# A change to a kernel

A Trainium2 kernel in raw Bass. Each change is traced through the code before it is run; then its result is given, and at the end why.

## The inputs

The reference program's inputs, by name, type and shape:

~~~text
L0_attn_hidden_states: float32 [2, 1024, 256]
L0_attn_Wq: float32 [2048, 256]
L0_attn_Wk: float32 [512, 256]
L0_attn_Wv: float32 [512, 256]
L0_attn_Wo: float32 [256, 2048]
L0_ffn_gate_w: float32 [64, 256]
L0_ffn_w_gate_up: float32 [64, 352, 256]
L0_ffn_w_down: float32 [64, 256, 176]
L0_ffn_ws_gate_up: float32 [704, 256]
L0_ffn_ws_down: float32 [256, 352]
~~~

## The kernel

This version passes the check below. Parts that the changes do not touch are left out, as marked.

~~~python
from contextlib import ExitStack
import numpy as np
import concourse.bass as bass
from concourse import mybir
F32 = mybir.dt.float32
F32R = mybir.dt.float32r
BF16 = mybir.dt.bfloat16
I32 = mybir.dt.int32
U32 = mybir.dt.uint32
ALU = mybir.AluOpType
ACT = mybir.ActivationFunctionType
AX = mybir.AxisListType
P = 128
B, S, H = 2, 1024, 256
T = B * S
HK = H // P
NH, NKV, HD = 16, 4, 128
GROUP = NH // NKV
HALF = S // 2
TILES = T // P
BT = S // P
WCOLS = (GROUP + 2) * HD
# ... lines 23 to 37 stand in the diff
MASKED = -1.0e30
KV_ROUND = 2
ROUNDS = B * NKV // KV_ROUND
# ... lines 41 to 83 left out
def attention(nc, dram, resid, consts):
    with ExitStack() as ctx:
        def sb(name, shape, dt=F32):
            return ctx.enter_context(nc.sbuf_tensor(name, shape, dt))
        def sem(name):
            return ctx.enter_context(nc.semaphore(name))
# ... lines 90 to 92 left out
        x_hi, x_lo = sb("x_hi", [P, HK, S], F32R), sb("x_lo", [P, HK, S], F32R)
# ... lines 94 to 101 left out
        turned = pair_of("turned", [P, HALF], F32)
# ... lines 103 to 106 left out
        empty = sb("empty", [P, ROW])
# ... lines 108 to 110 left out
        pt_ps = [ctx.enter_context(nc.psum_tensor(f"pt{i}", [P, 512], F32)) for i in range(2)]
        o_ps = ctx.enter_context(nc.psum_tensor("o_ps", [P, 512], F32))
        proj_ps = ctx.enter_context(nc.psum_tensor("proj_ps", [P, 512], F32))
        tables_in, resid_in = sem("tables_in"), sem("resid_in")
        x_in, w_in, wo_in, empty_out = sem("x_in"), sem("w_in"), sem("wo_in"), sem("empty_out")
        consts_made, const_step = sem("consts_made"), sem("const_step")
        x_hi_made, x_split = sem("x_hi_made"), sem("x_split")
# ... lines 118 to 142 left out
        def _(sp):
            sp.dma_start(cos[:], dram["cos"]).then_inc(tables_in, 16)
            sp.dma_start(sin[:], dram["sin"]).then_inc(tables_in, 16)
            def body(k, first, last):
# ... lines 147 to 150 left out
                for n in range(FIRST, FIRST + STEPS):
                    i = at(SPLIT_X, n)
                    if runs(i, SPLITS, first, last):
                        sp.wait_ge(x_split, now(k, SPLITS, i))
                        sp.dma_start(x_raw[:], dram["xT"][bass.ds(batch_of(k + i // SPLITS), 1), i % 2]
                                     .rearrange("o p k t -> (o p) k t")).then_inc(x_in, 16)
# ... lines 157 to 165 left out
                                     .rearrange("o p h c -> (o p) h c")).then_inc(wo_in, 16)
                    if first and n == FIRST + STEPS - 1:
                        sp.dma_start(resid[:], dram["x"].rearrange("(i p) c -> p i c", p=P)).then_inc(resid_in, 16)
# ... lines 169 to 175 stand in the diff
            sp.wait_ge(resid_in, 16)
        @block.gpsimd
        def _(pool):
            pool.sem_inc(x_split, SPLITS)
            pool.sem_inc(w_split, SPLITS)
            pool.sem_inc(wo_split, SPLITS)
            for s in (sin_made, turn_made, turn_split):
                pool.sem_inc(s, len(ROPES))
            pool.memset(ident[:], 0.0).then_inc(const_step, 1)
            pool.memset(causal[:], 0.0).then_inc(const_step, 1)
            pool.memset(empty[:], 0.0).then_inc(const_step, 1)
# ... lines 187 to 368 left out
        def _(pe):
# ... lines 370 to 381 left out
            def body(k, first, last):
# ... lines 383 to 428 left out
                for n in range(FIRST, FIRST + STEPS):
# ... lines 430 to 456 left out
                    if runs(j, PAIRS, first, last):
# ... lines 458 to 463 left out
                        for t in (range(count // 2) if n % 2 == 0 else range(count // 2, count)):
                            q0 = P if t == count - 1 else 0
                            qs = slice(q0, 2 * P)
                            mm = products(o_ps[:, qs], (v_hi[u][:, t, :], v_lo[u][:, t, :]),
                                          (pt_hi[j % 2][:, t, qs], pt_lo[j % 2][:, t, qs]), t == 0, t == count - 1)
                        if n % 2 == 1:
                            mm.then_inc(o_summed, 1)
                    use = fill_at(n)
# ... lines 472 to 477 stand in the diff
            return ctx.enter_context(nc.sbuf_tensor(name, shape, dt))
        def sem(name):
            return ctx.enter_context(nc.semaphore(name))
# ... lines 481 to 487 stand in the diff
        top_id = sb("top_id", [P, TILES, 8])
        shifted, exp_all = sb("shifted", [P, TILES, E]), sb("exp_all", [P, TILES, E])
        exp_top = sb("exp_top", [P, TILES, TOPK])
# ... lines 491 to 494 left out
        before, ones = sb("before", [P, P], BF16), sb("ones", [P, P], BF16)
        counts, counts_int = sb("counts", [P, E]), sb("counts_int", [P, E], I32)
        blocks, blocks_to, first_row = sb("blocks", [P, E]), sb("blocks_to", [P, E]), sb("first_row", [P, E])
        one_row = sb("one_row", [P, E])
        slot_of = sb("slot_of", [P, TILES, E])
# ... lines 500 to 513 stand in the diff
        moments_made, deviation_made, normed = sem("moments_made"), sem("deviation_made"), sem("normed")
        xt_turned, xt_made, logits_made = sem("xt_turned"), sem("xt_made"), sem("logits_made")
# ... lines 516 to 541 stand in the diff
            pool.memset(ones[:], 1.0).then_inc(const_step, 1)
            pool.memset(one_row[:], 1.0).then_inc(const_step, 1)
            pool.memset(goes_with[:], 1.0).then_inc(const_step, 1)
# ... lines 545 to 551 left out
            pool.iota(goes_with[:, :, :, 0], [[P, TILES], [T, WAYS]], base=0, channel_multiplier=1,
                      allow_small_or_imprecise_dtypes=True).then_inc(const_step, 1)
# ... lines 554 to 586 stand in the diff
            def then(ins):
                steps[0] += 1
                ins.then_inc(dve_step, 1)
                dve.wait_ge(dve_step, steps[0])
# ... lines 591 to 596 left out
            dve.tensor_scalar(deviation[:], moments[:, :, 1], EPS_LN, None, ALU.add).then_inc(moments_made, 1)
            dve.wait_ge(deviation_made, 1)
# ... lines 599 to 611 left out
            dve.tensor_tensor(exp_top[:], top[:, :, 0:TOPK], top[:, :, 0:1].broadcast_to([P, TILES, TOPK]),
                              ALU.subtract).then_inc(shifted_made, 1)
            dve.wait_ge(shifted_made, 1)
# ... lines 615 to 623 left out
            dve.sem_inc(mask_made, 1)
            dve.wait_ge(places_made, 1)
            then(dve.tensor_scalar(counts[:], counts_ps[:, 0:E], float(BLK - 1), None, ALU.add))
# ... lines 627 to 633 stand in the diff
            then(dve.tensor_tensor(slot_of[:], places_ps[:].rearrange("p (i e) -> p i e", e=E),
                                   first_row[:].unsqueeze(1).broadcast_to([P, TILES, E]), ALU.add))
# ... lines 636 to 638 left out
            dve.tensor_copy(slots_int[:], slots[:]).then_inc(slots_made, 1)
            dve.wait_ge(exps_made, 2)
            dve.tensor_reduce(sum_all[:], exp_all[:], AX.X, ALU.add)
            then(dve.tensor_reduce(sum_top[:], exp_top[:], AX.X, ALU.add))
            then(dve.scalar_tensor_tensor(out=sum_top[:], in0=sum_all[:], scalar=EPS_TOPK, in1=sum_top[:],
                                          op0=ALU.mult, op1=ALU.add))
# ... lines 645 to 665 stand in the diff
                    pe.wait_ge(xt_made, i - 1)
                for k in range(HK):
                    mm = nc.tensor.transpose(xt_ps[i % 2][:, k * P:(k + 1) * P], resid[:, i, k * P:(k + 1) * P], ident[:])
                mm.then_inc(xt_turned, 1)
            turn(0)
            for i in range(TILES):
                if i + 1 < TILES:
# ... lines 673 to 679 stand in the diff
            pe.wait_ge(consts_set, 1)
            picks = mask[:, (TOPK - 1) % 2]
            for i in range(TILES):
                mm = nc.tensor.matmul(counts_ps[:, 0:E], ones[:], picks[:, i, :], start=(i == 0), stop=(i == TILES - 1))
            mm.then_inc(places_made, 1)
            for i in range(TILES):
                out = places_ps[:, i * E:(i + 1) * E]
                mm = nc.tensor.matmul(out, before[:], picks[:, i, :], start=True, stop=(i == 0))
# ... lines 688 to 724 stand in the diff
        parts_in = [sem(f"parts_in{i}") for i in range(RING)]
        parts_used, dve_step = sem("parts_used"), sem("dve_step2")
        variance_made, deviation_made, normed, out_done = sem("variance_made"), sem("deviation_made"), sem("normed2"), sem("out_done")
        block = ctx.enter_context(nc.Block())
# ... lines 729 to 772 stand in the diff
                    pool.indirect_dma_start(
# ... lines 774 to 914 stand in the diff
    angle = np.concatenate([angle, angle], axis=-1).T
    sin = np.sin(angle) * HD ** -0.25
# ... lines 917 to 920 left out
        resid = ctx.enter_context(nc.sbuf_tensor("resid", [P, TILES, H], F32))
        consts = {"ident": ctx.enter_context(nc.sbuf_tensor("ident", [P, P], F32)),
                  "table": ctx.enter_context(nc.sbuf_tensor("table", [1, P + 1], I32))}
# ... lines 924 to 926 left out
def kernel(**inputs):
    import concourse.bacc as bacc
    from concourse.bass_utils import run_bass_kernel_spmd
    def given(name):
        return np.asarray(inputs[f"L0_{name}"])
    x = given("attn_hidden_states").reshape(T, H)
    cos, sin = rope_tables()
    qkv = np.concatenate([given("attn_Wq").reshape(NKV, GROUP * HD, H), given("attn_Wk").reshape(NKV, HD, H),
                          given("attn_Wv").reshape(NKV, HD, H)], axis=1)
    shared_up = given("ffn_ws_gate_up").reshape(2, SHARED, FFN, H).transpose(1, 0, 2, 3).reshape(SHARED, 2 * FFN, H)
# ... lines 937 to 944 stand in the diff
        "cos": cos, "sin": sin,
# ... lines 946 to 952 stand in the diff
    nc = bacc.Bacc("TRN2", target_bir_lowering=False, num_devices=1)
    dram = {k[3:]: nc.dram_tensor(k, v.shape, F32, kind="ExternalInput").ap() for k, v in arrays.items()}
# ... lines 955 to 961 stand in the diff
    return got.results[0]["out"]
~~~

## The check

Each version is built for the chip and then run in the instruction-level simulator with its race detector on. The run must end, and the outputs must be finite and agree with the reference within bounds. A version can fail by a data race, a semaphore race, a deadlock, NaN or inf, wrong values, a read of memory that it has not written, or a refusal by the build. The simulator fills memory that was never written with NaN and refuses most reads of bytes that still belong to an earlier tile.

## Change 1, to the kernel above

~~~diff
--- before.py
+++ after.py
@@ -23,15 +23,17 @@
 EPS_LN = 1e-5
 E, TOPK, FFN = 64, 6, 176
 SHARED = 2
-WAYS = TOPK + SHARED
+WAYS = TOPK
 TAIL = FFN - P
 UP_AT = 64
 GCOLS = 2 * P + UP_AT + TAIL
 BLK = 256
 SUB = BLK // P
-SHARED_BLOCKS = SHARED * T // BLK
-MAX_BLOCKS = SHARED_BLOCKS + T * TOPK // BLK + E - 1
-ROWS = (MAX_BLOCKS + 1) * BLK
+UNITS = SHARED * T // BLK
+MAX_BLOCKS = T * TOPK // BLK + E - 1
+LIST_BLOCKS = MAX_BLOCKS + 3
+ROWS = LIST_BLOCKS * BLK
+EMPTY_ROWS = 8
 ROW = H + 2
 SKIP = 1.0e6
 EPS_TOPK = 1e-20
@@ -169,7 +171,7 @@
                         sp.wait_ge(consts_made, 2)
                     if not first and n % 8 == 0:
                         sp.dma_start(dram["empty"][bass.ds(k * 8 + (n // 8 - 1), 1)].rearrange("o p r c -> (o p) r c"),
-                                     empty[:].unsqueeze(1).broadcast_to([P, 7, ROW])).then_inc(empty_out, 16)
+                                     empty[0:LIST_BLOCKS, :].unsqueeze(1).broadcast_to([LIST_BLOCKS, EMPTY_ROWS, ROW])).then_inc(empty_out, 16)
             run_rounds(sp, body)
             sp.wait_ge(empty_out, 16 * 8 * ROUNDS)
             sp.wait_ge(tables_in, 32)
@@ -472,6 +474,8 @@
                     if use and runs(use[1], per(use[0]), first, last):
                         fill(n, *use)
             run_rounds(pe, body)
+def done(n, back=0):
+    return n + 4 - back
 def routing(nc, dram, resid, consts):
     with ExitStack() as ctx:
         def sb(name, shape, dt=F32):
@@ -481,7 +485,7 @@
         ident = consts["ident"]
         stats, moments = sb("stats", [P, TILES, 6]), sb("moments", [P, TILES, 2])
         deviation, inv_dev = sb("deviation", [P, TILES]), sb("inv_dev", [P, TILES])
-        xt = sb("xt", [P, 2, HK, P])
+        xt = sb("xt", [P, HK, T])
         gate = sb("gate", [P, HK, E])
         logits = sb("logits", [P, TILES, E])
         top, top_at = sb("top", [P, TILES, 8]), sb("top_at", [P, TILES, 8], U32)
@@ -500,14 +504,20 @@
         product = sb("product", [P, TILES, E])
         slots, slots_int = sb("slots", [P, TILES, TOPK]), sb("slots_int", [P, TILES, TOPK], I32)
         goes_with = sb("goes_with", [P, TILES, WAYS, 2])
-        rows = sb("rows", [P, 2, WAYS, ROW])
+        rows = sb("rows", [P, TILES, WAYS, ROW])
         block_id = sb("block_id", [P, 1])
-        started, owner, owner_int = sb("started", [P, E]), sb("owner", [P, 2]), sb("owner_int", [P, 1], I32)
-        pairs, pairs_int = sb("pairs", [P, 1]), sb("pairs_int", [P, 1], I32)
+        started, owner, owner_int = sb("started", [P, E]), sb("owner", [P, 1]), sb("owner_int", [P, 1], I32)
+        triples, triples_int = sb("triples", [P, 1]), sb("triples_int", [P, 1], I32)
+        up_w, down_w = sb("shared_up", [P, SHARED, HK, GCOLS]), sb("shared_down", [P, SHARED, 2, H])
+        silu = [sb(f"shared_silu{i}", [P, 2, BLK]) for i in range(2)]
+        hidden = [sb(f"shared_hidden{i}", [P, 2, BLK]) for i in range(4)]
         logits_ps = ctx.enter_context(nc.psum_tensor("logits_ps", [P, TILES * E], F32))
         places_ps = ctx.enter_context(nc.psum_tensor("places_ps", [P, TILES * E], F32))
         xt_ps = [ctx.enter_context(nc.psum_tensor(f"xt_ps{i}", [P, 512], F32)) for i in range(2)]
         counts_ps = ctx.enter_context(nc.psum_tensor("counts_ps", [P, 512], F32))
+        gate_up_ps = [logits_ps[:, 512 * i:512 * (i + 1)] for i in range(2)]
+        tail_ps = xt_ps
+        y_ps = [places_ps[:, 512 * i:512 * (i + 1)] for i in range(2)]
         gate_in, table_out, table_in = sem("gate_in"), sem("table_out"), sem("table_in")
         consts_set, const_step, iotas = sem("consts_set"), sem("const_step"), sem("iotas")
         dve_step = sem("dve_step")
@@ -516,26 +526,23 @@
         shifted_made, exps_made = sem("shifted_made"), sem("exps_made")
         mask_made, places_made = sem("mask_made"), sem("places_made")
         slots_made, weights_made, table_made = sem("slots_made"), sem("weights_made"), sem("table_made")
-        rows_filled, rows_ready = sem("rows_filled"), sem("rows_ready")
-        sent = [sem(f"sent{i}") for i in range(2)]
-        shared_sent = [sem(f"shared_sent{i}") for i in range(2)]
+        rows_filled, rows_ready, sent = sem("rows_filled"), sem("rows_ready"), sem("sent")
+        shared_in = sem("shared_in")
+        gated, silu_made, hidden_made = sem("shared_gated"), sem("shared_silu_made"), sem("shared_hidden_made")
+        downed, added = sem("shared_downed"), sem("shared_added")
         block = ctx.enter_context(nc.Block())
-        shared_rows = dram["rows"][0:SHARED * T, :].rearrange("(s i p) c -> i s p c", s=SHARED, p=P)
         @block.sync
         def _(sp):
             sp.dma_start(gate[:], dram["gate"]).then_inc(gate_in, 16)
+            sp.dma_start(up_w[:], dram["shared_up"]).then_inc(shared_in, 16)
+            sp.dma_start(down_w[:, :, 0, :], dram["shared_down"]).then_inc(shared_in, 16)
+            sp.dma_start(down_w[0:TAIL, :, 1, :], dram["shared_down_tail"]).then_inc(shared_in, 16)
             sp.wait_ge(table_made, 1)
             sp.dma_start(dram["table"][0:P, :], owner_int[:]).then_inc(table_out, 16)
-            sp.dma_start(dram["table"][P:P + 1, :], pairs_int[0:1, :]).then_inc(table_out, 16)
+            sp.dma_start(dram["table"][P:P + 1, :], triples_int[0:1, :]).then_inc(table_out, 16)
             sp.wait_ge(table_out, 32)
             sp.dma_start(consts["table"][:], dram["table"].rearrange("r c -> c r")).then_inc(table_in, 16)
-            for i in range(TILES):
-                sp.wait_ge(rows_ready, i + 1)
-                for s in range(SHARED):
-                    sp.dma_start(shared_rows[i, s], rows[:, i % 2, TOPK + s, :]).then_inc(shared_sent[i % 2], 16)
             sp.wait_ge(table_in, 16)
-            for i in range(2):
-                sp.wait_ge(shared_sent[i], 16 * SHARED * TILES // 2)
         @block.gpsimd
         def _(pool):
             pool.memset(before[:], 1.0).then_inc(const_step, 1)
@@ -554,33 +561,37 @@
             pool.wait_ge(const_step, 8)
             pool.sem_inc(consts_set, 1)
             pool.wait_ge(slots_made, 1)
+            pool.wait_ge(rows_ready, 1)
             for i in range(TILES):
-                pool.wait_ge(rows_ready, i + 1)
                 for j in range(TOPK):
                     pool.indirect_dma_start(
                         out=dram["rows"], out_offset=bass.IndirectOffsetOnAxis(ap=slots_int[:, i, j:j + 1], axis=0),
-                        in_=rows[:, i % 2, j, :], in_offset=None, bounds_check=ROWS - 1,
-                        oob_is_err=False).then_inc(sent[i % 2], 16)
-            for i in range(2):
-                pool.wait_ge(sent[i], 16 * TOPK * TILES // 2)
+                        in_=rows[:, i, j, :], in_offset=None, bounds_check=ROWS - 1,
+                        oob_is_err=False).then_inc(sent, 16)
+            pool.wait_ge(sent, 16 * TOPK * TILES)
         @block.scalar
         def _(act):
             act.wait_ge(moments_made, 1)
             act.activation(deviation[:], deviation[:], ACT.Sqrt).then_inc(deviation_made, 1)
             for i in range(TILES):
                 act.wait_ge(xt_turned, i + 1)
-                if i >= 2:
-                    act.wait_ge(logits_made, i - 1)
-                act.activation(xt[:, i % 2].rearrange("p k t -> p (k t)"), xt_ps[i % 2][:, 0:H], ACT.Copy).then_inc(xt_made, 1)
-            act.wait_ge(shifted_made, 1)
-            act.activation(exp_all[:], shifted[:], ACT.Exp).then_inc(exps_made, 1)
-            act.activation(exp_top[:], exp_top[:], ACT.Exp).then_inc(exps_made, 1)
+                act.activation(xt[:, :, i * P:(i + 1) * P], xt_ps[i % 2][:, 0:H].rearrange("p (k t) -> p k t", k=HK),
+                               ACT.Copy).then_inc(xt_made, 1)
             for i in range(TILES):
-                if i >= 2:
-                    act.wait_ge(sent[i % 2], 16 * TOPK * (i // 2))
-                    act.wait_ge(shared_sent[i % 2], 16 * SHARED * (i // 2))
-                act.activation(rows[:, i % 2, :, 0:H], resid[:, i, :].unsqueeze(1).broadcast_to([P, WAYS, H]),
+                act.activation(rows[:, i, :, 0:H], resid[:, i, :].unsqueeze(1).broadcast_to([P, WAYS, H]),
                                ACT.Copy).then_inc(rows_filled, 1)
+                if i == TILES // 2:
+                    act.wait_ge(shifted_made, 1)
+                    act.activation(exp_all[:], shifted[:], ACT.Exp).then_inc(exps_made, 1)
+                    act.activation(exp_top[:], exp_top[:], ACT.Exp).then_inc(exps_made, 1)
+            act.sem_inc(silu_made, 3)
+            with act.Fori(0, UNITS // 4) as q:
+                for u in range(4):
+                    n = 4 * q + u
+                    act.wait_ge(gated, done(n))
+                    act.wait_ge(hidden_made, done(n, 2))
+                    nc.scalar.activation(silu[u % 2][:, 0, :], gate_up_ps[u % 2][:, 0:BLK], ACT.Silu)
+                    nc.scalar.activation(silu[u % 2][0:TAIL, 1, :], tail_ps[u % 2][0:TAIL, 0:BLK], ACT.Silu).then_inc(silu_made, 1)
         @block.vector
         def _(dve):
             steps = [0]
@@ -627,7 +638,7 @@
             then(dve.tensor_copy(counts_int[:], counts[:]))
             then(dve.tensor_scalar(counts_int[:], counts_int[:], BLK.bit_length() - 1, None, ALU.logical_shift_right))
             then(dve.tensor_copy(blocks[:], counts_int[:]))
-            then(dve.tensor_tensor_scan(blocks_to[:], one_row[:], blocks[:], float(SHARED_BLOCKS), ALU.mult, ALU.add))
+            then(dve.tensor_tensor_scan(blocks_to[:], one_row[:], blocks[:], 0.0, ALU.mult, ALU.add))
             then(dve.tensor_tensor(started[:], blocks_to[:], blocks[:], ALU.subtract))
             then(dve.tensor_scalar(first_row[:], started[:], float(BLK), None, ALU.mult))
             dve.wait_ge(places_made, 2)
@@ -645,21 +656,46 @@
             then(dve.reciprocal(sum_top[:], sum_top[:]))
             then(dve.tensor_tensor(goes_with[:, :, 0:TOPK, 1], exp_top[:],
                                    sum_top[:].unsqueeze(2).broadcast_to([P, TILES, TOPK]), ALU.mult))
-            for i in range(TILES):
-                dve.wait_ge(rows_filled, i + 1)
-                dve.tensor_copy(rows[:, i % 2, :, H:ROW], goes_with[:, i]).then_inc(rows_ready, 1)
-                if i == 0:
-                    then(dve.tensor_scalar(started[:], started[:], block_id[:], None, ALU.is_le))
-                    then(dve.tensor_reduce(owner[:, 0:1], started[:], AX.X, ALU.add))
-                    then(dve.tensor_scalar(owner[:, 1:2], block_id[:], float(SHARED_BLOCKS // SHARED), None, ALU.is_ge))
-                    then(dve.tensor_tensor(owner[:, 0:1], owner[:, 0:1], owner[:, 1:2], ALU.add))
-                    then(dve.tensor_copy(owner_int[:], owner[:, 0:1]))
-                    then(dve.tensor_copy(pairs_int[:], blocks_to[:, E - 1:E]))
-                    dve.tensor_scalar(pairs_int[:], pairs_int[:], 1, None,
-                                      ALU.logical_shift_right).then_inc(table_made, 1)
+            dve.wait_ge(rows_filled, TILES)
+            dve.tensor_copy(rows[:, :, :, H:ROW], goes_with[:]).then_inc(rows_ready, 1)
+            then(dve.tensor_scalar(started[:], started[:], block_id[:], None, ALU.is_le))
+            then(dve.tensor_reduce(owner[:], started[:], AX.X, ALU.add))
+            then(dve.tensor_scalar(owner[:], owner[:], 1.0, None, ALU.subtract))
+            then(dve.tensor_copy(owner_int[:], owner[:]))
+            then(dve.tensor_scalar(triples[:], blocks_to[:, E - 1:E], 171.0, 171.0, ALU.mult, ALU.add))
+            then(dve.tensor_copy(triples_int[:], triples[:]))
+            dve.tensor_scalar(triples_int[:], triples_int[:], 9, None,
+                              ALU.logical_shift_right).then_inc(table_made, 1)
+            dve.sem_inc(hidden_made, 3)
+            dve.sem_inc(added, 3)
+            def hide(first, u):
+                n, chunk = first + u, first // 2 + u // 2
+                dve.wait_ge(silu_made, done(n))
+                dve.wait_ge(downed, done(chunk, 2))
+                dve.tensor_tensor(hidden[u % 4][:, 0, :], silu[u % 2][:, 0, :], gate_up_ps[u % 2][:, BLK:2 * BLK], ALU.mult)
+                dve.tensor_tensor(hidden[u % 4][0:TAIL, 1, :], silu[u % 2][0:TAIL, 1, :],
+                                  tail_ps[u % 2][UP_AT:UP_AT + TAIL, 0:BLK], ALU.mult).then_inc(hidden_made, 1)
+            def add(first, u):
+                chunk = first // 2 + u // 2
+                dve.wait_ge(downed, done(chunk))
+                tok = resid[:].rearrange("p i c -> p (i c)")[:, bass.ds(chunk * (2 * H), 2 * H)]
+                dve.tensor_tensor(tok, y_ps[u // 2 % 2], tok, ALU.add).then_inc(added, 1)
+            hide(0, 0)
+            hide(0, 1)
+            with dve.Fori(0, UNITS // 4 - 1) as q:
+                for u in (2, 4):
+                    hide(4 * q, u)
+                    hide(4 * q, u + 1)
+                    add(4 * q, u - 2)
+            hide(UNITS - 4, 2)
+            hide(UNITS - 4, 3)
+            add(UNITS - 4, 0)
+            add(UNITS - 4, 2)
         @block.tensor
         def _(pe):
             pe.wait_ge(gate_in, 16)
+            pe.sem_inc(gated, 3)
+            pe.sem_inc(downed, 3)
             def turn(i):
                 pe.wait_ge(normed, i + 1)
                 if i >= 2:
@@ -673,7 +709,7 @@
                     turn(i + 1)
                 pe.wait_ge(xt_made, i + 1)
                 for k in range(HK):
-                    mm = nc.tensor.matmul(logits_ps[:, i * E:(i + 1) * E], xt[:, i % 2, k, :], gate[:, k, :],
+                    mm = nc.tensor.matmul(logits_ps[:, i * E:(i + 1) * E], xt[:, k, i * P:(i + 1) * P], gate[:, k, :],
                                           start=(k == 0), stop=(k == HK - 1))
                 mm.then_inc(logits_made, 1)
             pe.wait_ge(mask_made, 1)
@@ -688,37 +724,67 @@
                 for k in range(i):
                     mm = nc.tensor.matmul(out, ones[:], picks[:, k, :], start=False, stop=(k == i - 1))
             mm.then_inc(places_made, 1)
-def done(n, back=0):
-    return n + 3 - back
+            def gate_up(first, u):
+                n = first + u
+                pe.wait_ge(hidden_made, done(n, 2))
+                for out, c, z in ((gate_up_ps[u % 2][:, 0:BLK], 0, P), (gate_up_ps[u % 2][:, BLK:2 * BLK], P, 2 * P),
+                                  (tail_ps[u % 2][0:GCOLS - 2 * P, 0:BLK], 2 * P, GCOLS)):
+                    for k in range(HK):
+                        mm = nc.tensor.matmul(out, up_w[:, u % 2, k, c:z], xt[:, k, bass.ds((first // 2 + u // 2) * BLK, BLK)],
+                                              start=(k == 0), stop=(k == HK - 1))
+                mm.then_inc(gated, 1)
+            def down(first, u):
+                chunk = first // 2 + u // 2
+                pe.wait_ge(hidden_made, done(first + u + 1))
+                pe.wait_ge(added, done(chunk, 2))
+                for t in range(SUB):
+                    tok = slice(t * P, (t + 1) * P)
+                    out = y_ps[u // 2 % 2][:, t * H:(t + 1) * H]
+                    for v in range(SHARED):
+                        part = hidden[(u + v) % 4]
+                        nc.tensor.matmul(out, part[:, 0, tok], down_w[:, v, 0, :], start=(v == 0), stop=False)
+                        mm = nc.tensor.matmul(out, part[0:TAIL, 1, tok], down_w[0:TAIL, v, 1, :],
+                                              start=False, stop=(v == SHARED - 1))
+                mm.then_inc(downed, 1)
+            pe.wait_ge(shared_in, 48)
+            gate_up(0, 0)
+            gate_up(0, 1)
+            pe.wait_ge(slots_made, 1)
+            with pe.Fori(0, UNITS // 4 - 1) as q:
+                for u in (2, 4):
+                    gate_up(4 * q, u)
+                    gate_up(4 * q, u + 1)
+                    down(4 * q, u - 2)
+            gate_up(UNITS - 4, 2)
+            gate_up(UNITS - 4, 3)
+            down(UNITS - 4, 0)
+            down(UNITS - 4, 2)
 def experts(nc, dram, resid, consts, out):
     with ExitStack() as ctx:
         def sb(name, shape, dt=F32):
             return ctx.enter_context(nc.sbuf_tensor(name, shape, dt))
         def sem(name):
             return ctx.enter_context(nc.semaphore(name))
-        def both(name):
-            return [sem(f"{name}{i}") for i in range(2)]
+        def three(name, shape, dt=F32):
+            return [sb(f"{name}{i}", shape, dt) for i in range(3)]
         ident, table = consts["ident"], consts["table"]
-        up_w = [sb(f"up_w{i}", [P, HK, GCOLS]) for i in range(2)]
-        down_w = [sb(f"down_w{i}", [P, 2, H]) for i in range(2)]
-        x_in = [sb(f"x_in{i}", [P, SUB, ROW]) for i in range(2)]
-        xt = [sb(f"xt{i}", [P, HK, BLK]) for i in range(2)]
-        silu = [sb(f"silu{i}", [P, 2, BLK]) for i in range(2)]
-        hidden = [sb(f"hidden{i}", [P, 2, BLK]) for i in range(2)]
-        y_sb = [sb(f"y_sb{i}", [P, SUB, H]) for i in range(2)]
-        dest = [sb(f"dest{i}", [P, SUB], I32) for i in range(2)]
-        goes_with = sb("goes_with_all", [P, MAX_BLOCKS + 1, SUB, 2])
-        RING = 4
+        up_raw, up_hi, up_lo = three("up_raw", [P, HK, GCOLS]), three("up_hi", [P, HK, GCOLS], F32R), three("up_lo", [P, HK, GCOLS], F32R)
+        down_w, x_in = three("down_w", [P, 2, H]), three("x_in", [P, SUB, ROW])
+        x_hi, x_lo = three("xt_hi", [P, HK, BLK], F32R), three("xt_lo", [P, HK, BLK], F32R)
+        silu, hidden = three("silu", [P, 2, BLK]), three("hidden", [P, 2, BLK])
+        y_sb, dest, weight = three("y_sb", [P, SUB, H]), three("dest", [P, SUB], I32), three("weight", [P, SUB])
+        RING, GROUP_TILES = 4, 4
         parts = [sb(f"parts{i}", [P, WAYS, H]) for i in range(RING)]
         total = sb("total", [P, 2, H])
         stats, moments = sb("stats2", [P, TILES, 6]), sb("moments2", [P, TILES, 2])
         deviation, inv_dev = sb("deviation2", [P, TILES]), sb("inv_dev2", [P, TILES])
-        xt_ps = ctx.enter_context(nc.psum_tensor("x_ps", [P, 512], F32))
-        gate_up_ps = [ctx.enter_context(nc.psum_tensor(f"gate_up{i}", [P, 512], F32)) for i in range(2)]
-        tail_ps = [ctx.enter_context(nc.psum_tensor(f"tail{i}", [P, 512], F32)) for i in range(2)]
-        y_ps = [ctx.enter_context(nc.psum_tensor(f"y{i}", [P, 512], F32)) for i in range(2)]
-        up_in, down_in, rows_in, y_out = both("up_in"), both("down_in"), both("rows_in"), both("y_out")
-        x_turned, xt_made, goes_made = sem("x_turned"), sem("xt_made"), sem("goes_made")
+        x_ps = ctx.enter_context(nc.psum_tensor("x_ps", [P, 512], F32))
+        gate_up_ps = [ctx.enter_context(nc.psum_tensor(f"gate_up{i}", [P, 512], F32)) for i in range(3)]
+        tail_ps = [ctx.enter_context(nc.psum_tensor(f"tail{i}", [P, 512], F32)) for i in range(3)]
+        y_ps = ctx.enter_context(nc.psum_tensor("y_ps", [P, 512], F32))
+        up_in, down_in, rows_in, y_out = ([sem(f"{name}{i}") for i in range(3)] for name in ("up_in", "down_in", "rows_in", "y_out"))
+        x_turned, x_hi_made, x_split, noted = sem("x_turned"), sem("xt_hi_made"), sem("xt_split"), sem("noted")
+        up_hi_made, up_split = sem("up_hi_made"), [sem(f"up_split{k}") for k in range(HK)]
         gated, silu_made, hidden_made = sem("gated"), sem("silu_made"), sem("hidden_made")
         downed, y_made, y_sent = sem("downed"), sem("y_made"), sem("y_sent")
         send_begun, all_sent = sem("send_begun"), sem("all_sent")
@@ -729,44 +795,71 @@
         row_blocks = dram["rows"].rearrange("(n p s) c -> n p s c", p=P, s=SUB)
         results = dram["results"].rearrange("(j i p) c -> i p j c", j=WAYS, p=P)
         out_tiles = out.rearrange("b (i p) c -> (b i) p c", p=P)
-        def pairs_of(eng):
-            return eng.value_load(table[0:1, P:P + 1], min_val=SHARED_BLOCKS // 2, max_val=MAX_BLOCKS // 2)
+        def triples_of(eng):
+            return eng.value_load(table[0:1, P:P + 1], min_val=T * TOPK // BLK // 3, max_val=(MAX_BLOCKS + 1) // 3)
+        def block_of(i, u):
+            return 3 * i + u, u % 3, i + u // 3 + 1
+        def store(sp, g):
+            sp.wait_ge(normed, GROUP_TILES * (g + 1))
+            tiles = slice(g * GROUP_TILES, (g + 1) * GROUP_TILES)
+            sp.dma_start(out_tiles[tiles].rearrange("i p c -> p i c"), resid[:, tiles, :]).then_inc(out_done, 16)
         @block.sync
         def _(sp):
-            def load_rows(n, buf, count):
-                sp.wait_ge(x_turned, done(n, 2))
-                sp.wait_ge(goes_made, done(n, 2))
+            def expert_of(n):
+                return sp.value_load(table[0:1, bass.ds(n, 1)], min_val=0, max_val=E - 1)
+            def load_rows(i, u):
+                n, buf, _ = block_of(i, u)
+                sp.wait_ge(x_turned, done(n, 3))
+                sp.wait_ge(noted, done(n, 3))
                 sp.dma_start(x_in[buf][:], row_blocks[bass.ds(n, 1)].rearrange("o p s c -> (o p) s c")).then_inc(rows_in[buf], 16)
-            def load_weights(n, buf):
-                e = sp.value_load(table[0:1, bass.ds(n, 1)], min_val=0, max_val=E + SHARED - 1)
-                sp.wait_ge(gated, done(n, 2))
-                sp.dma_start(up_w[buf][:], dram["up"][bass.ds(e, 1)].rearrange("o p k c -> (o p) k c")).then_inc(up_in[buf], 16)
-                sp.wait_ge(downed, done(n, 2))
+            def load_up(i, u):
+                n, buf, _ = block_of(i, u)
+                e = expert_of(n)
+                for k in range(HK):
+                    sp.wait_ge(up_split[k], done(n, 3))
+                sp.dma_start(up_raw[buf][:], dram["up"][bass.ds(e, 1)].rearrange("o p k c -> (o p) k c")).then_inc(up_in[buf], 16)
+            def load_down(i, u):
+                n, buf, _ = block_of(i, u)
+                e = expert_of(n)
+                sp.wait_ge(downed, done(n, 3))
                 sp.dma_start(down_w[buf][:, 0, :], dram["down"][bass.ds(e, 1)].rearrange("o p c -> (o p) c")).then_inc(down_in[buf], 16)
                 sp.dma_start(down_w[buf][0:TAIL, 1, :], dram["down_tail"][bass.ds(e, 1)].rearrange("o p c -> (o p) c")).then_inc(down_in[buf], 16)
-            pairs = pairs_of(sp)
-            load_rows(0, 0, 0)
-            load_weights(0, 0)
-            load_rows(1, 1, 0)
-            with sp.Fori(0, pairs) as i:
-                for u in range(2):
-                    n = 2 * i + (1 + u)
-                    load_weights(n, (1 + u) % 2)
-                    load_rows(n + 1, u, 0)
+            triples = triples_of(sp)
+            load_up(0, 0)
+            load_rows(0, 0)
+            load_up(0, 1)
+            load_rows(0, 1)
+            load_down(0, 0)
+            load_up(0, 2)
+            with sp.Fori(0, triples) as i:
+                for u in range(1, 4):
+                    load_rows(i, u + 1)
+                    load_up(i, u + 2)
+                    load_down(i, u)
             sp.wait_ge(all_sent, 1)
             for t in range(TILES):
                 if t >= RING:
                     sp.wait_ge(parts_used, t - RING + 1)
                 sp.dma_start(parts[t % RING][:], results[t]).then_inc(parts_in[t % RING], 16)
-            for t in range(TILES):
-                sp.wait_ge(normed, t + 1)
-                sp.dma_start(out_tiles[t], resid[:, t, :]).then_inc(out_done, 16)
-            sp.wait_ge(out_done, 16 * TILES)
+                if t >= 2 * GROUP_TILES and t % GROUP_TILES == 0:
+                    store(sp, t // GROUP_TILES - 2)
+            store(sp, TILES // GROUP_TILES - 2)
+            store(sp, TILES // GROUP_TILES - 1)
+            sp.wait_ge(out_done, 16 * (TILES // GROUP_TILES))
         @block.gpsimd
         def _(pool):
-            pool.sem_inc(y_sent, 2)
+            pool.sem_inc(up_split[0], 3)
+            pool.sem_inc(y_sent, 1)
+            pool.sem_inc(y_out[1], 16 * SUB)
+            pool.sem_inc(y_out[2], 16 * SUB)
             last_row = pool.to_reg(WAYS * T - 1)
-            def send(n, buf):
+            def split_up(i, u):
+                n, buf, _ = block_of(i, u)
+                pool.wait_ge(up_hi_made, done(n))
+                pool.tensor_tensor(up_lo[buf][:, 0, :], up_raw[buf][:, 0, :], up_hi[buf][:, 0, :].bitcast(F32),
+                                   ALU.subtract).then_inc(up_split[0], 1)
+            def send(i, u):
+                n, buf, _ = block_of(i, u)
                 pool.wait_ge(y_made, done(n))
                 pool.sem_inc(send_begun, 1)
                 for s in range(SUB):
@@ -774,141 +867,184 @@
                         out=dram["results"], out_offset=bass.IndirectOffsetOnAxis(ap=dest[buf][:, s:s + 1], axis=0),
                         in_=y_sb[buf][:, s, :], in_offset=None, bounds_check=last_row,
                         oob_is_err=False).then_inc(y_out[buf], 16)
-            def sent(buf, count):
-                pool.wait_ge(y_out[buf], 16 * SUB * count)
+            def landed(i, u):
+                _, buf, count = block_of(i, u)
+                pool.wait_ge(y_out[buf], 16 * SUB * (count + (1 if buf else 0)))
                 pool.sem_inc(y_sent, 1)
-            pairs = pairs_of(pool)
-            send(0, 0)
-            with pool.Fori(0, pairs) as i:
-                sent(0, i + 1)
-                send(2 * i + 1, 1)
-                sent(1, i + 1)
-                send(2 * i + 2, 0)
-            sent(0, pairs + 1)
+            triples = triples_of(pool)
+            for u in range(3):
+                split_up(0, u)
+            with pool.Fori(0, triples) as i:
+                for u in range(1, 4):
+                    split_up(i, u + 2)
+                    landed(i, u - 3)
+                    send(i, u - 1)
+            landed(triples, -2)
+            landed(triples, -1)
+            send(triples, 0)
+            landed(triples, 0)
             pool.sem_inc(all_sent, 1)
         @block.scalar
         def _(act):
-            act.sem_inc(xt_made, 2)
-            act.sem_inc(silu_made, 2)
-            def turned(n, buf):
+            act.sem_inc(x_hi_made, 3)
+            act.sem_inc(up_hi_made, 3)
+            act.sem_inc(silu_made, 3)
+            def x_upper(i, u):
+                n, buf, _ = block_of(i, u)
                 act.wait_ge(x_turned, done(n))
-                act.wait_ge(gated, done(n, 2))
-                nc.scalar.activation(xt[buf][:].rearrange("p k t -> p (k t)"), xt_ps[:], ACT.Copy).then_inc(xt_made, 1)
-            def gate(n, buf):
+                act.wait_ge(gated, done(n, 3))
+                nc.scalar.activation(x_hi[buf][:].rearrange("p k t -> p (k t)"), x_ps[:], ACT.Copy).then_inc(x_hi_made, 1)
+            def up_upper(i, u):
+                n, buf, count = block_of(i, u)
+                act.wait_ge(up_in[buf], 16 * count)
+                act.wait_ge(gated, done(n, 3))
+                nc.scalar.activation(up_hi[buf][:], up_raw[buf][:], ACT.Copy).then_inc(up_hi_made, 1)
+            def gate(i, u):
+                n, buf, _ = block_of(i, u)
                 act.wait_ge(gated, done(n))
-                act.wait_ge(hidden_made, done(n, 2))
+                act.wait_ge(hidden_made, done(n, 3))
                 nc.scalar.activation(silu[buf][:, 0, :], gate_up_ps[buf][:, 0:BLK], ACT.Silu)
                 nc.scalar.activation(silu[buf][0:TAIL, 1, :], tail_ps[buf][0:TAIL, 0:BLK], ACT.Silu).then_inc(silu_made, 1)
-            pairs = pairs_of(act)
-            turned(0, 0)
+            triples = triples_of(act)
+            up_upper(0, 0)
+            x_upper(0, 0)
+            up_upper(0, 1)
+            x_upper(0, 1)
             gate(0, 0)
-            turned(1, 1)
-            with act.Fori(0, pairs) as i:
-                for u in range(2):
-                    n = 2 * i + (1 + u)
-                    gate(n, (1 + u) % 2)
-                    turned(n + 1, u)
-            act.wait_ge(variance_made, 1)
-            nc.scalar.activation(deviation[:], deviation[:], ACT.Sqrt).then_inc(deviation_made, 1)
+            up_upper(0, 2)
+            with act.Fori(0, triples) as i:
+                for u in range(1, 4):
+                    x_upper(i, u + 1)
+                    gate(i, u)
+                    up_upper(i, u + 2)
+            for g in range(TILES // GROUP_TILES):
+                act.wait_ge(variance_made, g + 1)
+                tiles = slice(g * GROUP_TILES, (g + 1) * GROUP_TILES)
+                nc.scalar.activation(deviation[:, tiles], deviation[:, tiles], ACT.Sqrt).then_inc(deviation_made, 1)
         @block.vector
         def _(dve):
-            dve.sem_inc(goes_made, 2)
-            dve.sem_inc(hidden_made, 2)
-            dve.sem_inc(y_made, 2)
-            def note(n, buf, count):
+            dve.sem_inc(x_split, 3)
+            dve.sem_inc(noted, 3)
+            dve.sem_inc(up_split[1], 3)
+            dve.sem_inc(hidden_made, 3)
+            dve.sem_inc(y_made, 3)
+            def take_rows(i, u):
+                n, buf, count = block_of(i, u)
+                dve.wait_ge(x_hi_made, done(n))
+                dve.tensor_tensor(x_lo[buf][:].rearrange("p k t -> p (k t)"), x_ps[:],
+                                  x_hi[buf][:].rearrange("p k t -> p (k t)").bitcast(F32), ALU.subtract).then_inc(x_split, 1)
                 dve.wait_ge(rows_in[buf], 16 * count)
-                dve.tensor_copy(goes_with[:, bass.ds(n, 1)].rearrange("p o s c -> p (o s) c"), x_in[buf][:, :, H:ROW]).then_inc(goes_made, 1)
-            def hide(n, buf):
+                dve.wait_ge(y_sent, done(n, 3))
+                dve.tensor_copy(dest[buf][:], x_in[buf][:, :, H])
+                dve.tensor_copy(weight[buf][:], x_in[buf][:, :, H + 1]).then_inc(noted, 1)
+            def split_up(i, u):
+                n, buf, _ = block_of(i, u)
+                dve.wait_ge(up_hi_made, done(n))
+                dve.tensor_tensor(up_lo[buf][:, 1, :], up_raw[buf][:, 1, :], up_hi[buf][:, 1, :].bitcast(F32),
+                                  ALU.subtract).then_inc(up_split[1], 1)
+            def hide(i, u):
+                n, buf, _ = block_of(i, u)
                 dve.wait_ge(silu_made, done(n))
-                dve.wait_ge(downed, done(n, 2))
+                dve.wait_ge(downed, done(n, 3))
                 dve.tensor_tensor(hidden[buf][:, 0, :], silu[buf][:, 0, :], gate_up_ps[buf][:, BLK:2 * BLK], ALU.mult)
                 dve.tensor_tensor(hidden[buf][0:TAIL, 1, :], silu[buf][0:TAIL, 1, :], tail_ps[buf][UP_AT:UP_AT + TAIL, 0:BLK],
                                   ALU.mult).then_inc(hidden_made, 1)
-            def weigh(n, buf):
+            def weigh(i, u):
+                n, buf, _ = block_of(i, u)
                 dve.wait_ge(downed, done(n))
-                dve.wait_ge(y_sent, done(n, 2))
-                dve.wait_ge(goes_made, done(n))
-                dve.tensor_copy(dest[buf][:], goes_with[:, bass.ds(n, 1), :, 0].rearrange("p o s -> p (o s)"))
-                for s in range(SUB):
-                    ins = dve.tensor_tensor(y_sb[buf][:, s, :], y_ps[buf][:, s * H:(s + 1) * H],
-                                            goes_with[:, bass.ds(n, 1), s, 1].broadcast_to([P, H]), ALU.mult)
-                ins.then_inc(y_made, 1)
-            pairs = pairs_of(dve)
-            note(0, 0, 1)
+                dve.wait_ge(noted, done(n))
+                dve.tensor_tensor(y_sb[buf][:], y_ps[:].rearrange("p (s c) -> p s c", s=SUB),
+                                  weight[buf][:].unsqueeze(2).broadcast_to([P, SUB, H]), ALU.mult).then_inc(y_made, 1)
+            triples = triples_of(dve)
+            split_up(0, 0)
+            take_rows(0, 0)
+            split_up(0, 1)
+            take_rows(0, 1)
             hide(0, 0)
-            note(1, 1, 1)
-            with dve.Fori(0, pairs) as i:
-                hide(2 * i + 1, 1)
-                note(2 * i + 2, 0, i + 2)
-                weigh(2 * i, 0)
-                hide(2 * i + 2, 0)
-                note(2 * i + 3, 1, i + 2)
-                weigh(2 * i + 1, 1)
-            weigh(2 * pairs, 0)
+            split_up(0, 2)
+            with dve.Fori(0, triples) as i:
+                for u in range(1, 4):
+                    take_rows(i, u + 1)
+                    hide(i, u)
+                    weigh(i, u - 1)
+                    split_up(i, u + 2)
+            weigh(triples, 0)
             steps = [0]
             def then(ins):
                 steps[0] += 1
                 ins.then_inc(dve_step, 1)
                 dve.wait_ge(dve_step, steps[0])
+            def norm(g):
+                tiles = slice(g * GROUP_TILES, (g + 1) * GROUP_TILES)
+                dve.wait_ge(deviation_made, g + 1)
+                then(dve.reciprocal(inv_dev[:, tiles], deviation[:, tiles]))
+                for t in range(g * GROUP_TILES, (g + 1) * GROUP_TILES):
+                    dve.tensor_scalar(resid[:, t, :], resid[:, t, :], moments[:, t, 0:1], inv_dev[:, t:t + 1],
+                                      ALU.subtract, ALU.mult).then_inc(normed, 1)
             for t in range(TILES):
                 dve.wait_ge(parts_in[t % RING], 16 * (t // RING + 1))
-                ins = dve.tensor_reduce(total[:, t % 2, :], parts[t % RING][:].rearrange("p j c -> p c j"), AX.X, ALU.add)
-                ins.then_inc(parts_used, 1)
+                dve.tensor_reduce(total[:, t % 2, :], parts[t % RING][:].rearrange("p j c -> p c j"), AX.X,
+                                  ALU.add).then_inc(parts_used, 1)
                 dve.wait_ge(parts_used, t + 1)
                 then(dve.tensor_tensor(resid[:, t, :], resid[:, t, :], total[:, t % 2, :], ALU.add))
                 then(dve.bn_stats(stats[:, t, :], resid[:, t, :]))
                 then(dve.bn_aggr(moments[:, t, :], stats[:, t, :]))
-            dve.tensor_scalar(deviation[:], moments[:, :, 1], EPS_LN, None, ALU.add).then_inc(variance_made, 1)
-            dve.wait_ge(deviation_made, 1)
-            then(dve.reciprocal(inv_dev[:], deviation[:]))
-            for t in range(TILES):
-                dve.tensor_scalar(resid[:, t, :], resid[:, t, :], moments[:, t, 0:1], inv_dev[:, t:t + 1],
-                                  ALU.subtract, ALU.mult).then_inc(normed, 1)
+                g = t // GROUP_TILES
+                if t % GROUP_TILES == GROUP_TILES - 1:
+                    tiles = slice(g * GROUP_TILES, (g + 1) * GROUP_TILES)
+                    dve.tensor_scalar(deviation[:, tiles], moments[:, tiles, 1], EPS_LN, None, ALU.add).then_inc(variance_made, 1)
+                if t % GROUP_TILES == 0 and g > 0:
+                    norm(g - 1)
+            norm(TILES // GROUP_TILES - 1)
         @block.tensor
         def _(pe):
-            pe.sem_inc(x_turned, 2)
-            pe.sem_inc(gated, 2)
-            pe.sem_inc(downed, 2)
-            def turn(n, buf, count):
+            pe.sem_inc(x_turned, 3)
+            pe.sem_inc(gated, 3)
+            pe.sem_inc(downed, 3)
+            def turn(i, u):
+                n, buf, count = block_of(i, u)
                 pe.wait_ge(rows_in[buf], 16 * count)
-                pe.wait_ge(xt_made, done(n, 1))
+                pe.wait_ge(x_split, done(n, 1))
                 for k in range(HK):
                     for s in range(SUB):
-                        mm = nc.tensor.transpose(xt_ps[:, k * BLK + s * P:k * BLK + (s + 1) * P],
+                        mm = nc.tensor.transpose(x_ps[:, k * BLK + s * P:k * BLK + (s + 1) * P],
                                                  x_in[buf][:, s, k * P:(k + 1) * P], ident[:])
                 mm.then_inc(x_turned, 1)
-            def gate_up(n, buf, count):
-                pe.wait_ge(up_in[buf], 16 * count)
-                pe.wait_ge(xt_made, done(n))
-                pe.wait_ge(hidden_made, done(n, 2))
+            def gate_up(i, u):
+                n, buf, _ = block_of(i, u)
+                pe.wait_ge(x_split, done(n))
+                for k in range(HK):
+                    pe.wait_ge(up_split[k], done(n))
+                pe.wait_ge(hidden_made, done(n, 3))
                 for out, c, z in ((gate_up_ps[buf][:, 0:BLK], 0, P), (gate_up_ps[buf][:, BLK:2 * BLK], P, 2 * P),
                                   (tail_ps[buf][0:GCOLS - 2 * P, 0:BLK], 2 * P, GCOLS)):
                     for k in range(HK):
-                        mm = nc.tensor.matmul(out, up_w[buf][:, k, c:z], xt[buf][:, k, :], start=(k == 0), stop=(k == HK - 1))
+                        nc.tensor.matmul(out, up_hi[buf][:, k, c:z], x_hi[buf][:, k, :], start=(k == 0), stop=False)
+                        nc.tensor.matmul(out, up_hi[buf][:, k, c:z], x_lo[buf][:, k, :], start=False, stop=False)
+                        mm = nc.tensor.matmul(out, up_lo[buf][:, k, c:z], x_hi[buf][:, k, :], start=False, stop=(k == HK - 1))
                 mm.then_inc(gated, 1)
-            def down(n, buf, count):
+            def down(i, u):
+                n, buf, count = block_of(i, u)
                 pe.wait_ge(down_in[buf], 32 * count)
                 pe.wait_ge(hidden_made, done(n))
-                pe.wait_ge(y_made, done(n, 2))
+                pe.wait_ge(y_made, done(n, 1))
                 for s in range(SUB):
                     tok = slice(s * P, (s + 1) * P)
-                    nc.tensor.matmul(y_ps[buf][:, s * H:(s + 1) * H], hidden[buf][:, 0, tok], down_w[buf][:, 0, :],
+                    nc.tensor.matmul(y_ps[:, s * H:(s + 1) * H], hidden[buf][:, 0, tok], down_w[buf][:, 0, :],
                                      start=True, stop=False)
-                    mm = nc.tensor.matmul(y_ps[buf][:, s * H:(s + 1) * H], hidden[buf][0:TAIL, 1, tok], down_w[buf][0:TAIL, 1, :],
+                    mm = nc.tensor.matmul(y_ps[:, s * H:(s + 1) * H], hidden[buf][0:TAIL, 1, tok], down_w[buf][0:TAIL, 1, :],
                                           start=False, stop=True)
                 mm.then_inc(downed, 1)
-            pairs = pairs_of(pe)
-            turn(0, 0, 1)
-            gate_up(0, 0, 1)
-            turn(1, 1, 1)
-            with pe.Fori(0, pairs) as i:
-                gate_up(2 * i + 1, 1, i + 1)
-                turn(2 * i + 2, 0, i + 2)
-                down(2 * i, 0, i + 1)
-                gate_up(2 * i + 2, 0, i + 2)
-                turn(2 * i + 3, 1, i + 2)
-                down(2 * i + 1, 1, i + 1)
-            down(2 * pairs, 0, pairs + 1)
+            triples = triples_of(pe)
+            turn(0, 0)
+            gate_up(0, 0)
+            turn(0, 1)
+            with pe.Fori(0, triples) as i:
+                for u in range(1, 4):
+                    gate_up(i, u)
+                    turn(i, u + 1)
+                    down(i, u - 1)
+            down(triples, 0)
 def rope_tables():
     inv = (1.0 / 10000.0 ** (np.arange(0, HD, 2, dtype=np.float64) / HD)).astype(np.float32)
     angle = (np.arange(S, dtype=np.float32)[:, None] * inv[None, :]).astype(np.float64)
@@ -937,8 +1073,9 @@
     up = np.concatenate([shared_up, given("ffn_w_gate_up")], axis=0)
     gap = np.zeros((E + SHARED, UP_AT - TAIL, H), up.dtype)
     up = np.concatenate([up[:, 0:P], up[:, FFN:FFN + P], up[:, P:FFN], gap, up[:, FFN + P:]], axis=1)
-    shared_down = given("ffn_ws_down").reshape(H, SHARED, FFN).transpose(1, 0, 2)
-    down = np.concatenate([shared_down, given("ffn_w_down")], axis=0).transpose(0, 2, 1)
+    up = up.reshape(E + SHARED, GCOLS, HK, P).transpose(0, 3, 2, 1)
+    shared_down = given("ffn_ws_down").reshape(H, SHARED, FFN).transpose(2, 1, 0)
+    down = given("ffn_w_down").transpose(0, 2, 1)
     arrays = {
         "x": x,
         "xT": x.reshape(B, 2, HALF, HK, P).transpose(0, 1, 4, 3, 2),
@@ -946,7 +1083,8 @@
         "w": qkv.reshape(NKV, WCOLS, HK, P).transpose(0, 3, 2, 1),
         "wo": given("attn_Wo").reshape(H, NKV, GROUP, HD).transpose(1, 3, 2, 0),
         "gate": given("ffn_gate_w").reshape(E, HK, P).transpose(2, 1, 0),
-        "up": up.reshape(E + SHARED, GCOLS, HK, P).transpose(0, 3, 2, 1),
+        "shared_up": up[0:SHARED].transpose(1, 0, 2, 3), "up": up[SHARED:],
+        "shared_down": shared_down[0:P], "shared_down_tail": shared_down[P:],
         "down": down[:, 0:P], "down_tail": down[:, P:],
     }
     arrays = {f"in_{k}": np.ascontiguousarray(v) for k, v in arrays.items()}
@@ -955,7 +1093,7 @@
     dram["rows"] = nc.dram_tensor("rows_dram", (ROWS, ROW), F32, kind="Internal").ap()
     dram["results"] = nc.dram_tensor("results_dram", (WAYS * T, H), F32, kind="Internal").ap()
     dram["table"] = nc.dram_tensor("table_dram", (P + 1, 1), I32, kind="Internal").ap()
-    dram["empty"] = dram["rows"][SHARED * T:, :].rearrange("(n p r) c -> n p r c", p=P, r=7)
+    dram["empty"] = dram["rows"].rearrange("(n p r) c -> n p r c", p=LIST_BLOCKS, r=EMPTY_ROWS)
     out = nc.dram_tensor("out", (B, S, H), F32, kind="ExternalOutput").ap()
     build(nc, dram, out)
     got = run_bass_kernel_spmd(nc, [arrays], core_ids=[0])
~~~

### Trace

1. The hunks in order.
- Constants: `WAYS = TOPK`, `UNITS`, `LIST_BLOCKS`, `EMPTY_ROWS`; `ROWS` changes.
- Attention: the store of `empty` uses partitions 0 to 113 and 8 repeats.
- `done` moves up and adds 4 instead of 3.
- Routing tensors: `xt` holds all tokens, `rows` holds all tiles, and `up_w`, `down_w`, `silu`, `hidden`, `triples` are new. `logits_ps`, `xt_ps` and `places_ps` get second names.
- Routing semaphores: one `sent`, plus `shared_in` and five for the shared experts.
- Routing sync and Pool: shared weights are loaded, shared row stores are removed, and the scatter waits once on `rows_ready`.
- Routing scalar, vector and tensor: row filling is unrolled over all tiles; the table becomes triples; `hide`, `add`, `gate_up`, `down` loops are added.
- Experts: three buffers each, high and low splits, x_ps/y_ps single banks, Pool takes `split_up` and `landed`, and the norm works in groups of four tiles.
- Host arrays and `dram["empty"]` follow the layout.

2. List sizes. `MAX_BLOCKS` = 2048*6/256 + 63 = 111, `LIST_BLOCKS` = 114, `ROWS` = 29184. One store covers 114*8 = 912 rows, and 29184/912 = 32. `ROUNDS` is 2*4/2 = 4, with 8 stores each, so 32 stores cover the list exactly. This closes.

3. Space. In routing, `rows` takes 16*6*258*4 = 99072 bytes, `xt` 16384, `resid` 16384, shared weights 5888 + 4096, `silu` 4096 and `hidden` 8192: 154112 bytes. The printed [P, 16, 64] tensors add about 20 KiB; the rest is partly left out, but some 37 KiB remain for it below the usable 208 KiB. PSUM in routing is 2+2+2+1 = 7 banks; in experts it is 1+3+3+1 = 8 banks. Each matmul output stays inside one bank.

4. Routing PSUM reuse. Does `gate_up(0, 0)` overwrite `logits_ps` before the vector engine has read it? It waits `hidden_made` >= done(0, 2) = 2, and only `dve.sem_inc(hidden_made, 3)` provides that. The increment is a sequencer instruction, so it does not prove that the immediately preceding instruction completed. The last `places_ps` read is inside `then(...)`, which waits for its completion, and the later chain of `then` calls follows. The ScalarE reads of `xt_ps` completed before the tensor queue passed `pe.wait_ge(xt_made, i + 1)` for i = 15. The reuse closes on the printed lines.

5. Shared-expert loops. `UNITS` is 2*2048/256 = 16. ScalarE does 4*4 units; `hide` runs 2 + 3*4 + 2 = 16 times; `down` and `add` run 3*2 + 2 = 8 times. At q = 0 `hide(0, 4)` needs `downed` >= done(2, 2) = 4, supplied by `down(0, 0)`, which needs `hidden_made` >= done(1) = 5, met by `hide(0, 1)`. `down` for chunk 2 needs `added` >= 4, given by `add(0, 0)`. At the last trip q = 2 units 10 to 13 are handled, then 14 and 15 after the loop. Accumulation groups in a bank run one after another, so a `start` clears no open sum. `resid` is written by `add` only after `rows_filled` reached 16, and the transposes finished earlier. No cycle and no race here.

6. Table. `triples` = (b+1)*171 >> 9. For b = 48: 49*171 = 8379, giving 16. For b = 111: 112*171 = 19152, giving 37. Both bounds of `triples_of` hold, and at least 16 trips run. The last block index, 3*37 = 111, has a row block, and prefetch reaches block 112 in rows and up to 113 in the table. The bounds hold.

7. Experts, counting `y_sent`. Pool starts with `pool.sem_inc(y_sent, 1)` and adds one in each `landed`. The vector engine waits in `take_rows`: `dve.wait_ge(y_sent, done(n, 3))`, that is n + 1. Block 0 needs 1, block 1 needs 2, block 2 needs 3. Is each supplied before its supplier needs something later?

8. Prologue. DVE runs `split_up(0, 0)`, `take_rows(0, 0)`, `split_up(0, 1)`, then `take_rows(0, 1)`, which needs y_sent = 2. Pool runs `split_up` for blocks 0, 1, 2, and enters the loop at u = 1: `split_up(0, 3)`, `landed(0, -2)`, `send(0, 0)`.
`split_up(0, 3)` waits `up_hi_made` >= 7, so ScalarE must reach `up_upper(0, 3)`. Before it stand `x_upper(0, 2)` and `gate(0, 1)`. `x_split` for block 1 is incremented before the y_sent wait inside `take_rows`, so PE can do `gate_up(0, 1)` and `turn(0, 2)`; `load_up(0, 3)` needs both `up_split` >= 4, already met. ScalarE gets through.
`landed(0, -2)` has buf = 1, count = 0, needs 32, and the initial increment of `y_out[1]` meets it. y_sent becomes 2, and `take_rows(0, 1)` finishes.

9. First loop trip. DVE goes on with `hide(0, 0)` and `split_up(0, 2)`, then at u = 1 runs in this order: `take_rows(i, u + 1)`, `hide(i, u)`, `weigh(i, u - 1)`. `take_rows(0, 2)` waits `y_sent` >= done(2, 3) = 3, while y_sent is 2.
The third count must come from `landed(0, -1)`, Pool's u = 2 trip. Before that Pool stands in `send(0, 0)` at `pool.wait_ge(y_made, done(n))`, needing 4. `y_made` starts at 3 by `dve.sem_inc(y_made, 3)`, and its fourth count comes from `weigh(0, 0)`, which DVE issues only after `take_rows(0, 2)`. Each queue waits for the other.

10. Could another increment of either semaphore release it? The printed block increments `y_sent` only in the initial line and in `landed`, and `y_made` only in the initial line and in `weigh`. Each engine takes its own waits in program order, so nothing behind them can run. The cycle does not depend on DMA timing or the data: triples is at least 16.

11. Remaining waits. Loads wait three blocks back: `load_up(0, 3)` on `up_split`, `load_rows(0, 3)` on `noted` >= 4, met by `take_rows(0, 0)`. `y_ps` is protected by `y_made` done(n, 1), and `x_ps` by `x_split` done(n, 1). These counts agree with their buffers. The `landed` counts are also right: block 3i-2 needs i sends plus the initial 32. The offset of `y_sent` protects `dest[buf]` correctly; the fault is the place of that wait relative to `weigh` on one side and of `landed` behind `send` on the other.

12. Weighing. The routing part shows no earlier fault on the printed lines. In experts the vector queue at `take_rows(0, 2)` and the Pool queue at `send(0, 0)` block each other on every schedule, and the other engines then run out of work. The forecast is a deadlock in the first trip of the experts loop.

Verdict before the run: it deadlocks (chance of passing: 3 in 100).

### Result

The version deadlocked.

~~~text
DeadlockException: Deadlock detected!
simulate(): machine quiescent with 7 timeline(s) still parked — deadlock:
  Core 0: DVE waits for PL, PL waits for DVE.
  The program has branches, so an instruction said to be still to come may never run.
  Core 0: DVE is stuck at I-10552 (TensorCopy, kernel.py:938): y_sent (Sem189) is 2 and must be >= 3. PL I-10345 (EventSemaphore, just before kernel.py:866) adds 1 on each pass of its loop, and PL is stuck in that loop at I-10349; 5 more instructions would add to it.
  Core 0: PL is stuck at I-10349 (EventSemaphore, just before kernel.py:866): y_made (Sem188) is 3 and must be >= 4. DVE I-10566 (TensorTensor, kernel.py:956) would add 1, but comes 8 instructions after I-10552, where DVE is stuck; 3 more instructions would add to it.
  Core 0: ACT is stuck at I-10476 (EventSemaphore, just before kernel.py:896): x_turned (Sem177) is 7 and must be >= 8. PE I-10884 (Matmult, kernel.py:1010) adds 1 on each pass of its loop, and PE is stuck in that loop at I-10934; 2 more instructions would add to it.
  Core 0: SP is stuck at I-11078 (FusedRegOps, just before kernel.py:814): noted (Sem180) is 5 and must be >= 6. DVE I-10553 (TensorCopy, kernel.py:939) would add 1, but comes 1 instruction after I-10552, where DVE is stuck; 2 more instructions would add to it.
  Core 0: PE is stuck at I-10934 (EventSemaphore, just before kernel.py:1033): hidden_made (Sem186) is 4 and must be >= 5. DVE I-10561 (TensorTensor, kernel.py:950) would add 1, but comes 5 instructions after I-10552, where DVE is stuck; 2 more instructions would add to it.
~~~

## Trying a fix

Step 9 found this fault: DVE at `take_rows(0, 2)` has `y_sent` 2 and needs 3, while PL at `send(0, 0)` has `y_made` 3 and needs 4. The repair lets `weigh(i, u - 1)` issue before that `y_sent` wait.

~~~diff
--- before.py
+++ after.py
@@ -965,7 +965,7 @@
             with dve.Fori(0, triples) as i:
                 for u in range(1, 4):
-                    take_rows(i, u + 1)
                     hide(i, u)
                     weigh(i, u - 1)
+                    take_rows(i, u + 1)
                     split_up(i, u + 2)
             weigh(triples, 0)
~~~

`weigh(0, 0)` now raises `y_made` to 4, so Pool passes `send(0, 0)` and reaches `landed(0, -1)`. Its intervening `split_up(0, 4)` needs block 2's `x_split`, still incremented before the `y_sent` wait. `hide` and `weigh` need only blocks taken in earlier trips, and the tail waits only for issued scatters. No count or buffer changes. The remaining risk is a value error or race in code that the deadlock kept from running. Chance of passing: 88 in 100.

The patched version stopped with an error in the simulator.

~~~text
RuntimeError: Attempt to update semaphore #175 y_out1 in software dma but it must start at 0 and instead its value is 32
~~~

### A second try, on top of the first

The first fault is gone, and one that it hid now shows: `y_out1` is first used by a DMA in `send(0, 1)`, which stands behind the former deadlock. The simulator demands that a semaphore updated by a software DMA start at 0, but `y_out1` is 32. The change's `pool.sem_inc(y_out[1], 16 * SUB)` put it there, SUB being 2; `y_out[2]` gets the same preset. The Trainium skill's DMA page also asks for 0 at first DMA use. The presets serve `landed`, which adds one to `count` for nonzero `buf`. Without both, `landed(0, -2)` and `landed(0, -1)` have `count` 0 and wait for 0, while `landed(i, -2)` waits for 32 * i, exactly block 3i - 2 and its predecessors. Presets and added term must go together; no other printed DMA semaphore is preset.

~~~diff
--- before.py
+++ after.py
@@ -851,6 +851,4 @@
             pool.sem_inc(up_split[0], 3)
             pool.sem_inc(y_sent, 1)
-            pool.sem_inc(y_out[1], 16 * SUB)
-            pool.sem_inc(y_out[2], 16 * SUB)
             last_row = pool.to_reg(WAYS * T - 1)
             def split_up(i, u):
@@ -870,5 +868,5 @@
             def landed(i, u):
                 _, buf, count = block_of(i, u)
-                pool.wait_ge(y_out[buf], 16 * SUB * (count + (1 if buf else 0)))
+                pool.wait_ge(y_out[buf], 16 * SUB * count)
                 pool.sem_inc(y_sent, 1)
             triples = triples_of(pool)
~~~

All three `y_out` semaphores now start at 0, and every wait drops by the same 32 as its preset, so the scatters awaited stay the same. `y_sent` still gains one per `landed`, so the cured order holds. The new risk is a wait for 0 computed from the loop register on the first trip, which should pass at once. A race or wrong value later in the experts part remains possible, but no printed line points to one. Chance of passing: 86 in 100.

The patched version passed the check.

The last run passes with the loop's new order and without the presets; it does not test either edit alone, and the patched version was not run on a chip. Both faults are cured. Given up: the `x_lo` subtraction of block 3i + u + 1 now follows `weigh(i, u - 1)`, though only the `y_sent` wait needed to. Two slips: the tail also waits for `y_made` in `send(triples, 0)`; "every wait drops" is false of `y_out[0]`, never preset.

## Why change 1 failed

The first rule comes from the code: each queue takes its waits in order, so a wait must not stand ahead of the increment that its own supplier needs. Before the change the `y_sent` wait stood in `weigh`, ahead of the copy into `dest`, and `pool.sem_inc(y_sent, 2)` covered the first two blocks. The Trainium skill's hang page names unsatisfiable semaphore waits as a cause of hangs, so the same cycle should hang a chip too, though none was run.

The second rule is that a semaphore which a software DMA increments starts at 0. Before the change none of the `y_out` semaphores was preset: `sent` waited for `16 * SUB * count`, and the head start was given to `y_sent`, which only the Pool queue's own `sem_inc` raises. The first try's run shows the simulator's refusal of the preset, not what the preset would do on a chip.

The trace in hindsight. Step 9 decided the first run. Step 8's account of how Pool gets past `split_up(0, 3)` agrees with the stuck points, and step 10's closure holds in the printed block. Steps 8 and 11 count the initial 32 of `y_out` rightly but take it as allowed; the first try's run refused it once Pool got past the deadlock. The forecast of a deadlock was still right, since it came first. Step 3's space total rests partly on left-out lines. Step 4 goes too far in saying that the reuse closes on the printed lines: it asks about `logits_ps`, and the vector engine's read of the logits stands on no printed line; the build settles the space, and the patched version passed with the routing part unchanged.

To carry over. When a buffer-reuse wait is moved to an earlier stage of a software pipeline, run the first trips of both queues by hand, and check that every wait that comes before the consumer's own first increment is met by the initial count or by increments that do not depend on what the consumer issues behind that wait, as `landed(0, -2)` meets the wait of `take_rows(0, 1)`. Give such initial counts only to semaphores that no software DMA increments.
